# A change to a kernel

A Trainium2 kernel in raw Bass. Each change is traced through the code before it is run; then its result is given, and at the end why.

## The inputs

From the reference program:

~~~python
kernel_name = 'mk_conv_attn_hybrid_d2_conv_nchw256_r4_12e807'
~~~

The reference program's inputs, by name, type and shape:

~~~text
x: float32 [4, 64, 16, 16]
L0_conv_w1: float32 [16, 64]
L0_conv_gamma: float32 [16]
L0_conv_beta: float32 [16]
L0_conv_mean: float32 [16]
L0_conv_var: float32 [16]
L0_conv_w2: float32 [196, 16]
L0_conv_b2: float32 [196]
L0_conv_wp: float32 [64, 64]
L1_attn_Wq: float32 [64, 512]
L1_attn_Wk: float32 [64, 512]
L1_attn_Wv: float32 [64, 512]
L1_attn_Wo: float32 [512, 64]
L1_ffn_Wr: float32 [64, 8]
L1_ffn_br: float32 [8]
L1_ffn_W1: float32 [8, 64, 128]
L1_ffn_b1: float32 [8, 128]
L1_ffn_W2: float32 [8, 128, 64]
L1_ffn_b2: float32 [8, 64]
L1_ffn_gamma: float32 [64]
L1_ffn_beta: float32 [64]
~~~

## The kernel

This version passes the check below. Parts that the changes do not touch are left out, as marked.

~~~python
from contextlib import ExitStack
import concourse.bass as bass
from concourse import mybir
F32 = mybir.dt.float32
BF16 = mybir.dt.bfloat16
U32 = mybir.dt.uint32
ALU = mybir.AluOpType
ACT = mybir.ActivationFunctionType
AX = mybir.AxisListType
P = 128
B, C, H, W = 4, 64, 16, 16
HW = H * W
BH = B // 2
TOK = P
NS = HW // TOK
NT = BH * NS * 2
NQ = BH * NS
K = 7
PAD = K // 2
GC = 16
G = C // GC
CR = C // 4
QUAD = 32
GPAIR = QUAD // GC
HP = H // 2
WINR = K + 1
TAP0 = 2 * W - 1
TAPS = TAP0 + P + 1
EDGES = [*range(PAD), *range(W - PAD, W)]
YBLK = 4
WB = W // YBLK
YROWS = [(1, 1), (1, 2), (1, 3), None, (2, 1), (2, 2), (3, 1)]
PART1, PART2, PART3 = slice(0, 4 * CR), slice(4 * CR, 6 * CR), slice(6 * CR, 7 * CR)
BIAS0 = 7 * CR
GRP = C // 2
HEADS = 8
EXP = 8
FF = 128
TOPK = 2
CAPACITY = -(-B * HW * 5 // (4 * EXP))
EPS = 1e-5
BANK = 512
NBANK = 8
F_BN, F_MASK, F_W1, F_PICK = 0, 4, 6, 6 + 2 * CR
F_GROUP = F_PICK + 4 * CR
F_END = F_GROUP + P
C_ID, C_BLK, C_MEAN = 0, P, 2 * P
C_HALF = C_MEAN + 1
C_SIGN = C_HALF + B
C_OFFS = C_SIGN + B * TOPK
C_END = C_OFFS + B * TOPK
VPARTS, GPART = (slice(0, 2), slice(2, 5)), slice(5, HEADS)
WARM = {"start": 9, "stats": 2, "bands": 1, "norm1": 1, "scores": 3,
        "softmax": 2, "wo": 4, "z": 2, "m": 2, "output": 2, "norm2": 1, "routing0": 4, "routing1": 4}
CHUNKS = [
    ("gn0", "V"), ("gn1", "V"), ("y", "A"), ("x0", "A"), ("x1", "A"), ("x2", "A"), ("ys0", "V"), ("ys1", "V"), ("ys2", "V"), ("ys3", "V"), ("x3", "A"),
    ("w0", "V"), ("w1", "V"), ("w2", "A"), ("w3", "A"), ("w4", "V"), ("w5", "A"), ("w6", "V"), ("w7", "A"),
    ("t0", "O"), ("t1", "O"), ("t2", "O"), ("t3", "O"), ("d0", "V"), ("d1", "V"), ("d2", "V"), ("d3", "V"),
    ("gram", "V"), ("eT", "A"), ("gk0", "V"), ("gk1", "A"), ("gks", "V"), ("attn0", "A"), ("attn1", "A"), ("astat", "V"),
    ("o0", "O"), ("o1", "O"), ("o2", "O"), ("z0", "V"), ("z1", "A"), ("z2", "V"), ("z3", "A"), ("m", "V"), ("o3", "O"),
    ("t2T", "A"), ("fT", "A"), ("fsum", "V"), ("logits", "V"), ("loads", "V"),
    ("h0", "A"), ("h1", "A"), ("h2", "A"), ("h3", "A"), ("gates", "V"), ("h4", "A"), ("h5", "A"),
    ("h6", "A"), ("h7", "A"), ("ffn0", "V"), ("ffn1", "V"), ("ffn2", "V"), ("ffn3", "V"), ("nT0", "V"), ("nT1", "V"),
]
INDEX = {name: j for j, (name, _) in enumerate(CHUNKS)}
FIRST = [(t, k, l) for t in range(BH) for k in range(TOPK) for l in range(2)]
E_ACT = [("product", 0), ("product", 1), ("read", 0), ("root", 0), ("product", 2), ("read", 1), ("apply", 0), ("root", 1),
         ("product", 3), ("read", 2), ("apply", 1), ("root", 2), ("read", 3), ("apply", 2), ("root", 3), ("apply", 3)]
E_DVE = [("product", 0), ("product", 1), ("stats", 0), ("moments", 0), ("product", 2), ("invert", 0), ("shift", 0), ("stats", 1),
         ("apply", 0), ("moments", 1), ("product", 3), ("invert", 1), ("shift", 1), ("stats", 2), ("apply", 1), ("moments", 2),
         ("invert", 2), ("shift", 2), ("stats", 3), ("apply", 2), ("moments", 3), ("invert", 3), ("shift", 3), ("apply", 3)]
def reads_until(j):
    return sum(1 for _, r in CHUNKS[:j + 1] if r == CHUNKS[j][1])
def build(nc, d, out):
    with ExitStack() as ctx:
        def sb(name, shape, dt=F32):
            return ctx.enter_context(nc.sbuf_tensor(name, shape, dt))
        def sem(name):
            return ctx.enter_context(nc.semaphore(name))
        consts = sb("consts", [P, C_END])
        ident = consts[:, C_ID:C_ID + P]
        blk = consts[:, C_BLK:C_BLK + P]
        front = sb("front", [P, F_END])
        bnv = front[:, F_BN:F_BN + 4]
        mask = front[:, F_MASK:F_MASK + 2]
        w1d = front[:, F_W1:F_W1 + 2 * CR]
        ypick = front[:, F_PICK:F_PICK + 4 * CR].bitcast(BF16).rearrange("p (l r) -> p l r", l=2)
        group = front[:, F_GROUP:F_GROUP + P]
        meanw = consts[:, C_MEAN:C_MEAN + 1]
        half_of = consts[:, C_HALF:C_HALF + B]
        sign_of = consts[0:B, C_SIGN:C_SIGN + B * TOPK]
        offs_of = consts[0:B, C_OFFS:C_OFFS + B * TOPK]
        ones = sb("ones", [P, P])
        eps = sb("eps", [P, 1])
        zeros = sb("zeros", [P, BANK], BF16)
        bn_t = sb("bn_t", [P, 7])
        w2r = sb("w2r", [P, G * K * K])
        w2a = sb("w2a", [P, G * K * K], BF16)
        w2d = sb("w2d", [P, G * K * K])
        w2b = sb("w2b", [P, G * K * K], BF16)
        w2c = sb("w2c", [P, G, K, K], BF16)
        wpg = sb("wpg", [P, GPAIR, 2, C])
        wq = sb("wq", [P, HEADS, 2, C])
        wk = sb("wk", [P, HEADS * C])
        wvT = sb("wvT", [P, HEADS // 2, C])
        wo = sb("wo", [P, HEADS, C])
        wr = sb("wr", [P, EXP])
        br = sb("br", [1, EXP])
        fw1 = sb("fw1", [P, EXP, FF])
        fw2 = sb("fw2", [P, EXP, C])
        fb1T = sb("fb1T", [P, EXP])
        fb2 = sb("fb2", [P, EXP, C])
        gb = sb("gb", [P, 2])
        x = sb("x", [P, BH, HW])
        xp = sb("xp", [P, BH, H + 2 * PAD, W])
        xg = sb("xg", [P, 2 * HW])
        gst = sb("gst", [P, 6])
        gmv = sb("gmv", [P, 2])
        gd = sb("gd", [P, 4])
        gs = sb("gs", [P, 2])
        taps = sb("taps", [P, G, 1 + len(EDGES), TAPS], BF16)
        yf = sb("yf", [P, WB, 2, BH * HP])
        yr = sb("yr", [P, 2, WB, 2, BH * HP])
        yc = sb("yc", [P, W, 2, 2, BH * HP], BF16)
        xw = sb("xw", [P, BH, HP, P])
        wt = sb("wt", [P, 2, BH, HP, 2, G, W])
        dsb = sb("dsb", [P, GPAIR, BH, H, W])
        t = sb("t", [P, NT, C])
        e = sb("e", [P, NT, C])
        eT = sb("eT", [P, BH, HW])
        gram = sb("gram", [P, BH, P])
        gk = sb("gk", [P, BH, HEADS, C])
        a = sb("a", [P, HEADS, BH, C])
        ac = sb("ac", [P, HEADS, BH, C])
        asq = sb("asq", [P, HEADS, BH, C])
        amax = sb("amax", [P, HEADS, BH])
        ast = sb("ast", [P, 2, HEADS, BH])
        asc = sb("asc", [P, 2, HEADS, BH])
        wqs = sb("wqs", [P, HEADS])
        wks = sb("wks", [P, HEADS])
        ar = sb("ar", [P, HEADS, BH])
        prob = sb("prob", [P, HEADS, BH, C])
        rsum = sb("rsum", [P, HEADS, BH])
        wos = sb("wos", [P, HEADS, BH, C])
        z = sb("z", [P, 2, HEADS // 2, BH, C])
        m = sb("m", [P, BH, 2, C])
        t2 = sb("t2", [P, NT, C])
        t2T = sb("t2T", [P, BH, HW])
        f = sb("f", [P, NT, C])
        fT = sb("fT", [P, BH, HW])
        fsm = sb("fsm", [P, B])
        rt = sb("rt", [B, 3, EXP])
        rsc = sb("rsc", [B, EXP])
        rs = sb("rs", [B, 8])
        top = sb("top", [B, 8])
        topi = sb("topi", [B, 8], U32)
        pick = sb("pick", [B, TOPK], U32)
        etop = sb("etop", [B, TOPK])
        gdiag = sb("gdiag", [B, B * TOPK])
        gate = sb("gate", [P, B, TOPK])
        w1s = sb("w1s", [P, BH, TOPK, FF])
        w2s = sb("w2s", [P, B, TOPK, C])
        b2s = sb("b2s", [P, B, C])
        h = sb("h", [P, B, TOPK, HW])
        fb = sb("fb", [P, NT, C])
        u = sb("u", [P, NT, C])
        n = sb("n", [P, NT, C])
        res = sb("res", [P, BH, HW])
        norms = {k: (sb(k + "_st", [P, NT, 6]), sb(k + "_mv", [P, NT, 2]), sb(k + "_sd", [P, NT]), sb(k + "_nb", [P, NQ])) for k in "efn"}
        ps = ctx.enter_context(nc.psum_tensor("ps", [P, NBANK, BANK], F32))
        def bank(name):
            return ps[:, INDEX[name] % NBANK, :]
        written = sem("psum_written")
        read_v = sem("psum_read_by_vector")
        read_a = sem("psum_read_by_scalar")
        read_o = sem("psum_sums_read_by_scalar")
        v_seq = sem("vector_steps")
        dma = {k: sem("loaded_" + k) for k in ("const", "x", "xg", "front", "w2", "wp", "wq", "wk", "wv", "wo", "wr", "w_ffn", "fb1", "fb2", "gb", "br")}
        stored = sem("stored")
        const = {k: sem("made_" + k) for k in ("wq", "taps", "gram", "m", "xp", "ones", "eps", "zeros", "bias_rows")}
        made = {k: sem("done_" + k) for k in (
            "taps", "e", "wqs", "wks", "prob", "f", "gate", "w1s", "w2s", "b2s", "n", "bn_std", "e_g", "e_nb", "attn_in", "f_g", "n_g",
            "e_rs", "f_rs", "n_rs", "f_nb", "n_nb", "attn_out", "e_var", "e_std", "f_var", "f_std", "n_var", "n_std", "result",
            "tap_parts", "score_maxima", "scores_centred_g", "score_deviations_inverted", "scores_scaled_g", "row_sums_inverted",
            "wo_scaled_g", "residual_bias", "group_variances", "group_deviations", "products_read_by_scalar",
            "gram_read_by_scalar", "scores_squared", "score_variances", "score_deviations", "scores_scaled_v", "m_read_by_scalar",
            "exp_first", "row_sum_inverted", "scaled_first_softmax", "two_best", "exp_second", "gate_difference", "gate_tanh",
            "gate_rows", "choice", "channel_moments",
            "bn_scale_shift", "reduction_parts", "w2_first", "w2_rest", "w2_second", "group_scales", "wo_scaled_v", "score_sums")}
        block = ctx.enter_context(nc.Block())
        def wait_chunk(eng, name):
            eng.wait_ge(written, INDEX[name] + 1)
        def wait_read(eng, name):
            j = INDEX[name]
            eng.wait_ge({"V": read_v, "A": read_a, "O": read_o}[CHUNKS[j][1]], reads_until(j))
        def involution_reads(eng, copy, names, read):
            for name in names:
                wait_chunk(eng, name)
                src = bank(name)
                i = int(name[1:])
                if name[0] == "x":
                    t_, q = divmod(4 * i, HP)
                    copy(xw[:, t_, q:q + 4, :], src).then_inc(read, 1)
                else:
                    g, w0 = i % G, 8 * (i // G)
                    copy(wt[:, :, :, :, :, g, w0:w0 + 8].rearrange("p l t q r w -> p (l t q) r w"),
                         src.rearrange("p (w r q) -> p q r w", w=8, r=2)).then_inc(read, 1)
        def read_product(eng, copy, i, quads, done):
            t_, s = divmod(i, NS)
            wait_chunk(eng, f"d{i}")
            for q in quads:
                r = slice(q * QUAD, (q + 1) * QUAD)
                g = q * GPAIR % G
                ins = copy(dsb[r, :, t_, 8 * s:8 * s + 8, :].rearrange("p g h w -> p h g w"),
                           bank(f"d{i}")[r, :].rearrange("p (h g w) -> p h g w", h=8, g=G)[:, :, g:g + GPAIR, :])
            ins.then_inc(done, 1)
        def choices(eng):
            return [nc.values_load_multi_w_load_instructions(
                pick[b:b + 1, :], engines=[eng.engine], min_val=0, max_val=EXP - 1,
                skip_runtime_bounds_check_because="pick keeps the low three bits only, so it is below EXP")[1] for b in range(B)]
        def edge_taps(copy, v, done):
            w = EDGES[v - 1]
            lo, hi = max(0, PAD - w), min(K, W + PAD - w)
            at = TAP0 - PAD
            dst = taps[:, :, v, at:at + K * W].rearrange("p g (i j) -> p g i j", j=W)[:, :, :, lo:hi]
            copy(dst, w2c[:, :, :, lo:hi]).then_inc(done, 1)
        def high_half(ap):
            return ap.bitcast(BF16).rearrange("p (n two) -> p n two", two=2)[:, :, 1]
        @block.sync
        def _(sp):
            sp.dma_start(front[:, :], d["front"]).then_inc(dma["front"], 16)
            sp.dma_start(w2r[:, :], d["w2r"]).then_inc(dma["w2"], 16)
            sp.dma_start(x[:, :, :], d["x"].rearrange("(t u) c h w -> (u c) t (h w)", t=BH)).then_inc(dma["x"], 16)
            sp.dma_start(wpg[:, :, :, :], d["wpg"]).then_inc(dma["wp"], 16)
            for l in range(2):
                sp.dma_start(wk[l * C:(l + 1) * C, :], d["L1_attn_Wk"]).then_inc(dma["wk"], 16)
            sp.wait_ge(const["wq"], 1)
            for l in range(2):
                sp.dma_start(wq[l * C:(l + 1) * C, :, l, :], d["L1_attn_Wq"].rearrange("c (h e) -> c h e", h=HEADS)).then_inc(dma["wq"], 16)
            sp.dma_start(wvT[:, :, :], d["wvT"]).then_inc(dma["wv"], 16)
            sp.dma_start(fb1T[:, :], d["b1T"]).then_inc(dma["fb1"], 16)
            for l in range(2):
                sp.dma_start(wo[l * C:(l + 1) * C, :, :], d["L1_attn_Wo"].rearrange("(e h) j -> e h j", h=HEADS)).then_inc(dma["wo"], 16)
            for l in range(2):
                sp.dma_start(gb[l * C:(l + 1) * C, 0:1], d["L1_ffn_gamma"].rearrange("(c o) -> c o", o=1)).then_inc(dma["gb"], 16)
                sp.dma_start(gb[l * C:(l + 1) * C, 1:2], d["L1_ffn_beta"].rearrange("(c o) -> c o", o=1)).then_inc(dma["gb"], 16)
            for l in range(2):
                sp.dma_start(fw1[l * C:(l + 1) * C, :, :], d["L1_ffn_W1"].rearrange("e c f -> c e f")).then_inc(dma["w_ffn"], 16)
            sp.dma_start(fw2[:, :, :], d["L1_ffn_W2"].rearrange("e f j -> f e j")).then_inc(dma["w_ffn"], 16)
            for i in range(BH):
                sp.wait_ge(made["result"], i + 1)
                sp.dma_start(out.rearrange("(t u) c h w -> (u c) t (h w)", t=BH)[:, i, :], res[:, i, :]).then_inc(stored, 16)
            sp.wait_ge(stored, 16 * BH)
        @block.gpsimd
        def _(pool):
            def zero(ap, name):
                return pool.memset(ap, 0.0).then_inc(const[name], 1)
            zero(xp[:, :, 0:PAD, :], "xp")
            zero(xp[:, :, PAD + H:, :], "xp")
            zero(taps[:, 0:G // 2, :, :], "taps")
            zero(wq[:, :, :, :], "wq")
# ... lines 262 to 271 left out
            def wide(v):
                return v.unsqueeze(3).to_broadcast([P, GPART.stop - GPART.start, BH, C])
# ... lines 274 to 280 left out
            pool.tensor_tensor(wos[:, GPART, :, :], wo[:, GPART, :].unsqueeze(2).to_broadcast([P, GPART.stop - GPART.start, BH, C]),
                               wide(rsum[:, GPART, :]), ALU.mult).then_inc(made["wo_scaled_g"], 1)
            pool.wait_ge(made["f"], NQ)
            pool.wait_ge(made["f_g"], NQ)
            for i in range(BH):
                pool.wait_ge(made["b2s"], i + 1)
                pool.tensor_tensor(fb[:, 4 * i:4 * i + 4, :].rearrange("p (s l) c -> p s (l c)", s=NS), f[:, 4 * i:4 * i + 4, :].rearrange("p (s l) c -> p s (l c)", s=NS),
                                   b2s[:, 2 * i:2 * i + 2, :].rearrange("p l c -> p (l c)").unsqueeze(1).to_broadcast([P, NS, P]), ALU.add).then_inc(made["residual_bias"], 1)
        @block.scalar
        def _(act):
# ... lines 291 to 293 left out
            def copy(dst, src):
                return act.activation(dst, src, ACT.Copy)
            def root(k, i):
                _, mv, sd, _ = norms[k]
                act.wait_ge(made[k + "_var"], i + 1)
                act.activation(sd[:, 2 * i:2 * i + 2], mv[:, 2 * i:2 * i + 2, 1], ACT.Sqrt, bias=eps[:, :]).then_inc(made[k + "_std"], 1)
            def apply(k, dst, src, i):
                _, _, sd, nb = norms[k]
                j = 2 * i + 1
                act.wait_ge(made[k + "_nb"], i + 1)
                act.activation(dst[:, j, :], src[:, j, :], ACT.Identity, scale=sd[:, j:j + 1], bias=nb[:, i:i + 1]).then_inc(made[k + "_g"], 1)
            def read_input(i):
                act.wait_ge(made["attn_in"], i + 1)
                copy(t[:, 2 * i:2 * i + 2, :], bank(f"t{i}")[:, 0:P]).then_inc(read_o, 1)
            def read_output(i):
                act.wait_ge(made["attn_out"], i + 1)
                copy(t2[:, 2 * i:2 * i + 2, :], bank(f"o{i}")[:, 0:P]).then_inc(read_o, 1)
# ... lines 311 to 365 left out
            copy(m[C:, :, 1, :], bank("m")[C:, 0:BH * C].rearrange("p (t j) -> p t j", t=BH)).then_inc(made["m_read_by_scalar"], 1)
            for i in range(NQ):
                read_output(i)
            root("f", 0)
# ... lines 370 to 377 left out
            act.wait_ge(dma["gb"], 64)
            wait_chunk(act, "t2T")
            act.activation(t2T[:, :, :], bank("t2T"), ACT.Identity, bias=gb[:, 1:2]).then_inc(read_a, 1)
            wait_read(act, "logits")
            act.activation(rt[:, 0, :], bank("logits")[0:B, 0:EXP], ACT.Exp, bias=rs[:, 0:1], accum_out=rs[:, 1:2]).then_inc(made["exp_first"], 1)
            wait_chunk(act, "fT")
            copy(fT[:, :, :], bank("fT")).then_inc(read_a, 1)
            act.wait_ge(made["scaled_first_softmax"], 1)
            act.activation(rt[:, 2, :], rt[:, 1, :], ACT.Exp, accum_out=rs[:, 3:4]).then_inc(made["exp_second"], 1)
# ... lines 387 to 408 left out
        def _(dve):
            steps = [0]
            def mark(ins):
                steps[0] += 1
                ins.then_inc(v_seq, 1)
            def after_mark():
                dve.wait_ge(v_seq, steps[0])
            def link(ins):
                mark(ins)
                after_mark()
            def newton(cases):
                for r, _, tmp in cases:
                    ins = dve.tensor_tensor(tmp, r, r, ALU.mult)
                link(ins)
                for _, v, tmp in cases:
                    ins = dve.scalar_tensor_tensor(tmp, tmp, -0.5, v, ALU.mult, ALU.mult)
                link(ins)
                for r, _, tmp in cases:
                    ins = dve.scalar_tensor_tensor(r, tmp, 1.5, r, ALU.add, ALU.mult)
                link(ins)
            counted = {}
            def stats(k, src, i):
                for j in (2 * i, 2 * i + 1):
                    ins = dve.bn_stats(norms[k][0][:, j, :], src[:, j, :])
                mark(ins)
                counted[k, i] = steps[0]
            def moments(k, i):
                st, mv, _, _ = norms[k]
                dve.wait_ge(v_seq, counted[k, i])
                dve.bn_aggr(mv[:, 2 * i, :], st[:, 2 * i, :])
                dve.bn_aggr(mv[:, 2 * i + 1, :], st[:, 2 * i + 1, :]).then_inc(made[k + "_var"], 1)
            def invert(k, i):
                sd = norms[k][2][:, 2 * i:2 * i + 2]
                dve.wait_ge(made[k + "_std"], i + 1)
                dve.reciprocal(sd, sd).then_inc(made[k + "_rs"], 1)
            def shift(k, i):
                _, mv, sd, nb = norms[k]
                j = 2 * i + 1
                dve.wait_ge(made[k + "_var"], i + 1)
                dve.wait_ge(made[k + "_rs"], i + 1)
                dve.scalar_tensor_tensor(nb[:, i:i + 1], mv[:, j, 0:1], -1.0, sd[:, j:j + 1], ALU.mult, ALU.mult).then_inc(made[k + "_nb"], 1)
            def apply(k, dst, src, i, tiles=1):
                _, mv, sd, _ = norms[k]
                dve.wait_ge(made[k + "_var"], i + 1)
                dve.wait_ge(made[k + "_rs"], i + 1)
                for j in range(2 * i, 2 * i + tiles):
                    ins = dve.tensor_scalar(dst[:, j, :], src[:, j, :], mv[:, j, 0:1], sd[:, j:j + 1], ALU.subtract, ALU.mult)
                ins.then_inc(made[k], 1)
            def add_output(i):
                dve.wait_ge(made["residual_bias"], i // NS + 1)
                wait_chunk(dve, f"ffn{i}")
                dve.tensor_tensor(u[:, 2 * i:2 * i + 2, :].rearrange("p i c -> p (i c)"), bank(f"ffn{i}")[:, 0:P],
                                  fb[:, 2 * i:2 * i + 2, :].rearrange("p i c -> p (i c)"), ALU.add).then_inc(read_v, 1)
# ... lines 462 to 544 left out
            def wide(v, part):
                return v[:, part, :].unsqueeze(3).to_broadcast([P, part.stop - part.start, BH, C])
            def row_sums(part):
                return dve.reduce_sum(rsum[:, part, :], prob[:, part, :, :], AX.X)
            def invert_sums(part):
                dve.reciprocal(rsum[:, part, :], rsum[:, part, :]).then_inc(made["row_sums_inverted"], 1)
            def scale_wo(part):
                return dve.tensor_tensor(wos[:, part, :, :], wo[:, part, :].unsqueeze(2).to_broadcast([P, part.stop - part.start, BH, C]),
                                         wide(rsum, part), ALU.mult).then_inc(made["wo_scaled_v"], 1)
# ... lines 554 to 597 left out
            for step, i in (stats, 0), (stats, 1), (moments, 0), (stats, 2), (moments, 1), (stats, 3), (invert, 0), (moments, 2), (shift, 0), \
# ... lines 599 to 604 left out
                else:
                    step("f", i)
            wait_chunk(dve, "fsum")
            dve.tensor_tensor(fsm[:, :].rearrange("p (t l) -> p t l", l=2), bank("fsum")[:, 0:BH].unsqueeze(2).to_broadcast([P, BH, 2]),
                              half_of.rearrange("p (t l) -> p t l", l=2), ALU.mult).then_inc(read_v, 1)
            wait_chunk(dve, "logits")
            dve.tensor_reduce(rs[:, 0:1], bank("logits")[0:B, 0:EXP], AX.X, ALU.max, negate=True).then_inc(read_v, 1)
            dve.wait_ge(made["exp_first"], 1)
            dve.reciprocal(rs[:, 2:3], rs[:, 1:2]).then_inc(made["row_sum_inverted"], 1)
            wait_chunk(dve, "loads")
            dve.tensor_scalar(rsc[:, :], bank("loads")[0:B, 0:EXP], float(HW) / CAPACITY, 1.0, ALU.mult, ALU.max).then_inc(read_v, 1)
            wait_read(dve, "loads")
            link(dve.reciprocal(rsc[:, :], rsc[:, :]))
            dve.scalar_tensor_tensor(rt[:, 1, :], rt[:, 0, :], rs[:, 2:3], rsc[:, :], ALU.mult, ALU.mult).then_inc(made["scaled_first_softmax"], 1)
# ... lines 619 to 637 left out
            wait_chunk(dve, "gates")
            dve.tensor_copy(gate[:, :, :].rearrange("p b k -> p (b k)"), bank("gates")[:, 0:B * TOPK]).then_inc(read_v, 1)
            wait_read(dve, "gates")
            dve.wait_ge(dma["fb2"], 16)
            for i in range(BH):
                bs = (2 * i, 2 * i + 1)
                for b in bs:
                    for k in range(TOPK):
                        dve.tensor_scalar(w2s[:, b, k, :].unsqueeze(1), fw2[:, bass.ds(chosen[b][k], 1), :], gate[:, b, k:k + 1], None, ALU.mult).then_inc(made["w2s"], 1)
                for b in bs:
                    ins = dve.tensor_scalar(b2s[:, b, :].unsqueeze(1), fb2[:, bass.ds(chosen[b][0], 1), :], gate[:, b, 0:1], None, ALU.mult)
                link(ins)
                for b in bs:
                    ins = dve.scalar_tensor_tensor(b2s[:, b, :].unsqueeze(1), fb2[:, bass.ds(chosen[b][1], 1), :], gate[:, b, 1:2], b2s[:, b, :].unsqueeze(1), ALU.mult, ALU.add)
                ins.then_inc(made["b2s"], 1)
            def result(i):
                wait_read(dve, "t2T")
                dve.wait_ge(dma["gb"], 64)
                wait_chunk(dve, f"nT{i}")
                dve.scalar_tensor_tensor(res[:, i, :], bank(f"nT{i}")[:, 0:HW], gb[:, 0:1], t2T[:, i, :], ALU.mult, ALU.add).then_inc(made["result"], 1)
            for step, i in (add_output, 0), (stats, 0), (add_output, 1), (moments, 0), (stats, 1), (add_output, 2), (moments, 1), (invert, 0), (stats, 2), \
                    (shift, 0), (invert, 1), (apply, 0), (add_output, 3), (moments, 2), (shift, 1), (stats, 3), (apply, 1), \
                    (invert, 2), (moments, 3), (shift, 2), (apply, 2), (invert, 3), (shift, 3), (apply, 3):
                if step is add_output:
                    add_output(i)
                elif step is stats:
                    wait_read(dve, f"ffn{i}")
                    stats("n", u, i)
                elif step is apply:
                    apply("n", n, u, i)
                else:
                    step("n", i)
            for i in range(BH):
                result(i)
        @block.tensor
        def _(pe):
            def begin(name):
                j = INDEX[name]
                if j >= NBANK:
                    wait_read(pe, CHUNKS[j - NBANK][0])
                return bank(name)
            def mm(dst, lhsT, rhs, start=True, stop=True):
                return pe.matmul(dst, lhsT, rhs, start=start, stop=stop)
            def keep_warm(name, n):
                dst = begin(name)
                for _ in range(n):
                    mm(dst, zeros[:, 0:P], zeros[:, :])
            pe.wait_ge(const["zeros"], 1)
            keep_warm("gn0", WARM["start"])
            pe.wait_ge(dma["front"], 16)
            pe.wait_ge(made["group_scales"], 2)
            for t_ in range(BH):
                mm(begin(f"gn{t_}")[:, 0:2], group[t_ * C:(t_ + 1) * C, :], gs[t_ * C:(t_ + 1) * C, :]).then_inc(written, 1)
            keep_warm("y", WARM["stats"])
            dst = begin("y")
            for t_ in range(BH):
                wait_read(pe, f"gn{t_}")
                for j in range(YBLK):
                    ins = mm(dst[2 * CR * j:2 * CR * (j + 1), t_ * HW // YBLK:(t_ + 1) * HW // YBLK], w1d, xp[:, t_, PAD:PAD + H, WB * j:WB * (j + 1)])
            ins.then_inc(written, 1)
            def windows(i):
                dst = begin(f"x{i}")
                for j in range(4):
                    t_, q = divmod(4 * i + j, HP)
                    ins = pe.transpose(dst[:, j * P:(j + 1) * P], xp[:, t_, 2 * q:2 * q + WINR, :], ident)
                ins.then_inc(written, 1)
            def spread(src, rows, done=False):
                for j in range(YBLK):
                    blk_ = slice(2 * CR * j, 2 * CR * (j + 1))
                    for l in range(2):
                        ins = mm(bank(f"ys{j}")[rows, 0:HW].rearrange("p (v o l q) -> p v o l q", v=WB, o=2, l=2)[:, :, :, l, :],
                                 ypick[blk_, l, 0:rows.stop - rows.start], high_half(src[blk_, :]).rearrange("p (v o q) -> p v o q", v=WB, o=2))
                    if done:
                        ins.then_inc(written, 1)
            y_parts = [yf[:, :, :, :].rearrange("p w r q -> p (w r q)"), *(yr[:, k, :, :, :].rearrange("p w r q -> p (w r q)") for k in range(2))]
            pe.wait_ge(const["xp"], 2)
            pe.wait_ge(dma["const"], 16)
            windows(0)
            wait_read(pe, "y")
            for j in range(YBLK):
                begin(f"ys{j}")
            spread(y_parts[0], PART1)
            windows(1)
            pe.wait_ge(made["reduction_parts"], 1)
            spread(y_parts[1], PART2)
            windows(2)
            pe.wait_ge(made["reduction_parts"], 2)
            spread(y_parts[2], PART3, True)
            windows(3)
            keep_warm("w0", WARM["bands"])
            pe.wait_ge(made["taps"], 1 + len(EDGES))
            for half in range(2):
                wait_read(pe, f"ys{2 * half + 1}")
                dsts = [begin(f"w{G * half + g}") for g in range(G)]
                for g in range(G):
                    for w in range(8 * half, 8 * half + 8):
                        v = EDGES.index(w) + 1 if w in EDGES else 0
                        for r in range(2):
                            at = TAP0 - W * r - w
                            c0 = ((w - 8 * half) * 2 + r) * 2 * BH * HP
                            ins = mm(dsts[g][:, c0:c0 + 2 * BH * HP], taps[:, g, v, at:at + P], yc[:, w, r, :, :])
                    ins.then_inc(written, 1)
            for i in range(NQ):
                t_, s = divmod(i, NS)
                mm(begin(f"t{i}")[:, 0:P], x[:, t_, s * TOK:(s + 1) * TOK], ident, True, False).then_inc(written, 1)
            wait_read(pe, "w6")
            wait_read(pe, "w7")
            def group_product(i):
                t_, s = divmod(i, NS)
                dst = begin(f"d{i}")
                for j in range(4):
                    q = 4 * s + j
                    for l in range(2):
                        ins = mm(dst[l * C:(l + 1) * C, j * P:(j + 1) * P], xw[:, t_, q, l * C:(l + 1) * C], wt[:, l, t_, q, :, :, :])
                ins.then_inc(written, 1)
            def project(i):
                t_, s = divmod(i, NS)
                wait_read(pe, f"d{i}")
                pe.wait_ge(made["products_read_by_scalar"], i + 1)
                for g in range(GPAIR):
                    ins = mm(bank(f"t{i}")[:, 0:P], dsb[:, g, t_, 8 * s:8 * s + 8, :], wpg[:, g, :, :], False, g == GPAIR - 1)
                ins.then_inc(made["attn_in"], 1)
            group_product(0)
            pe.wait_ge(dma["wp"], 16)
            for i in range(1, NQ):
                group_product(i)
                project(i - 1)
            project(NQ - 1)
            gram_, eT_ = begin("gram"), begin("eT")
            for i in range(NQ):
                t_, s = divmod(i, NS)
                pe.wait_ge(made["e"], i + 1)
                pe.wait_ge(made["e_g"], i + 1)
                last = mm(gram_[:, t_ * P:(t_ + 1) * P], e[:, 2 * i:2 * i + 2, :], e[:, 2 * i:2 * i + 2, :], s == 0, s == NS - 1)
                if i == NQ - 1:
                    last.then_inc(written, 1)
                ins = pe.transpose(eT_[:, i * P:(i + 1) * P], e[:, 2 * i:2 * i + 2, :], ident)
                if i == NQ - 1:
                    ins.then_inc(written, 1)
                if i < NQ - 2:
                    keep_warm("gk0", WARM["norm1"])
            pe.wait_ge(dma["wk"], 32)
            wait_read(pe, "gram")
            pe.wait_ge(made["gram_read_by_scalar"], 1)
            for i in range(2):
                dst = begin(f"gk{i}")
                for t_ in range(BH):
                    ins = mm(dst[:, t_ * HEADS // 2 * C:(t_ + 1) * HEADS // 2 * C], gram[:, t_, :], wk[:, i * HEADS // 2 * C:(i + 1) * HEADS // 2 * C])
                ins.then_inc(written, 1)
            dst = begin("gks")
            pe.wait_ge(made["wks"], 1)
            for t_ in range(BH):
                ins = mm(dst[:, t_ * HEADS:(t_ + 1) * HEADS], gram[:, t_, :], wks[:, :])
            ins.then_inc(written, 1)
            pe.wait_ge(dma["wq"], 32)
            for i in range(2):
                wait_read(pe, f"gk{i}")
                dst = begin(f"attn{i}")
                for q in range(HEADS // 2):
                    hd = i * HEADS // 2 + q
                    ins = mm(dst[:, q * P:(q + 1) * P], wq[:, hd, :, :], gk[:, :, hd, :])
                ins.then_inc(written, 1)
            for i in range(2):
                pe.wait_ge(made["scores_squared"], i + 1)
                keep_warm("astat", WARM["scores"])
            dst = begin("astat")
            pe.wait_ge(made["score_sums"], 1)
            mm(dst[:, 0:4 * HEADS], blk, ast[:, :, :, :]).then_inc(written, 1)
            wait_read(pe, "t3")
            for i, (name, count) in enumerate((("score_variances", 1), ("score_deviations_inverted", 1), ("prob", 1))):
                pe.wait_ge(made[name], count)
                mm(begin(f"o{i}")[:, 0:P], ident, t[:, 2 * i:2 * i + 2, :], True, False).then_inc(written, 1)
                keep_warm("z0", WARM["softmax"])
            dsts = [begin(f"z{j}") for j in range(4)]
            for hd in range(HEADS):
                if hd == VPARTS[1].start:
                    keep_warm("m", WARM["wo"])
                for j, part in enumerate(VPARTS):
                    if hd == part.start:
                        pe.wait_ge(made["wo_scaled_v"], j + 1)
                if hd == GPART.start:
                    pe.wait_ge(made["wo_scaled_g"], 1)
                for l in range(2):
                    r = slice(l * C, (l + 1) * C)
                    for t_ in range(BH):
                        c0 = (hd % 4 // 2 * BH + t_) * C
                        o = slice(hd % 2 * C, hd % 2 * C + C)
                        ins = mm(dsts[hd // 4 * 2 + l][o, c0:c0 + C], prob[r, hd, t_, :], wos[r, hd, t_, :])
                    if hd % 4 == 3:
                        ins.then_inc(written, 1)
            keep_warm("m", WARM["z"])
            pe.wait_ge(dma["wv"], 16)
            dst = begin("m")
            for i in range(HEADS // 2):
                if i % 2 == 0:
                    wait_read(pe, f"z{i}")
                    wait_read(pe, f"z{i + 1}")
                for l in range(2):
                    ins = mm(dst[l * C:(l + 1) * C, 0:BH * C], wvT[:, i, :], z[:, l, i, :, :], i == 0, i == HEADS // 2 - 1)
            ins.then_inc(written, 1)
            keep_warm("fsum", WARM["m"])
            wait_read(pe, "eT")
            wait_read(pe, "m")
            pe.wait_ge(made["m_read_by_scalar"], 1)
            for i in range(NQ):
                t_, s = divmod(i, NS)
                if i == NQ - 1:
                    mm(begin(f"o{i}")[:, 0:P], ident, t[:, 2 * i:2 * i + 2, :], True, False).then_inc(written, 1)
                mm(bank(f"o{i}")[:, 0:P], eT[:, t_, s * TOK:(s + 1) * TOK], m[:, t_, :, :], False, True).then_inc(made["attn_out"], 1)
            dst = begin("t2T")
            for i in range(NQ):
                wait_read(pe, f"o{i}")
                ins = pe.transpose(dst[:, i * P:(i + 1) * P], t2[:, 2 * i:2 * i + 2, :], ident)
                if i == NQ - 1:
                    ins.then_inc(written, 1)
                keep_warm("fsum", WARM["output"])
            fT_, fsum_ = begin("fT"), begin("fsum")
            for i in range(NQ):
                t_, s = divmod(i, NS)
                pe.wait_ge(made["f"], i + 1)
                pe.wait_ge(made["f_g"], i + 1)
                last = pe.transpose(fT_[:, i * P:(i + 1) * P], f[:, 2 * i:2 * i + 2, :], ident)
                if i == NQ - 1:
                    last.then_inc(written, 1)
                ins = mm(fsum_[:, t_:t_ + 1], f[:, 2 * i:2 * i + 2, :], meanw, s == 0, s == NS - 1)
                if i == NQ - 1:
                    ins.then_inc(written, 1)
                else:
                    keep_warm("logits", WARM["norm2"])
            dst = begin("logits")[0:B, 0:EXP]
            pe.wait_ge(const["ones"], 1)
            pe.wait_ge(dma["br"], 16)
            mm(dst, ones[0:1, 0:B], br[:, :], True, False)
            pe.wait_ge(dma["wr"], 32)
            wait_read(pe, "fsum")
            mm(dst, fsm[:, :], wr[:, :], False, True).then_inc(written, 1)
            dst = begin("loads")[0:B, 0:EXP]
            pe.wait_ge(made["row_sum_inverted"], 1)
            wait_read(pe, "logits")
            mm(dst, rs[:, 2:3].to_broadcast([B, B]), rt[:, 0, :]).then_inc(written, 1)
            for i in range(2):
                pe.wait_ge(made[("scaled_first_softmax", "two_best")[i]], 1)
                keep_warm("h0", WARM["routing%d" % i])
            wait_read(pe, "fT")
            for i, (t_, k, l) in enumerate(FIRST):
                r = slice(l * C, (l + 1) * C)
                if i == 4:
                    dst = begin("gates")[:, 0:B * TOPK]
                    pe.wait_ge(made["gate_rows"], 1)
                    mm(dst, ones[0:B, :], gdiag[:, :]).then_inc(written, 1)
                pe.wait_ge(made["w1s"], i + 1)
                mm(begin(f"h{i}")[:, 0:HW], w1s[r, t_, k, :], fT[r, t_, :]).then_inc(written, 1)
            for i in range(NQ):
                t_, s = divmod(i, NS)
                dst = begin(f"ffn{i}")
                wait_read(pe, f"h{4 * t_ + 3}")
                pe.wait_ge(made["w2s"], 4 * (t_ + 1))
                for l in range(2):
                    b = 2 * t_ + l
                    for k in range(TOPK):
                        ins = mm(dst[:, l * C:(l + 1) * C], h[:, b, k, s * TOK:(s + 1) * TOK], w2s[:, b, k, :], k == 0, k == TOPK - 1)
                ins.then_inc(written, 1)
            for i in range(BH):
                dst = begin(f"nT{i}")
                for s in range(NS):
                    j = NS * i + s
                    pe.wait_ge(made["n"], j + 1)
                    pe.wait_ge(made["n_g"], j + 1)
                    ins = pe.transpose(dst[:, s * P:(s + 1) * P], n[:, 2 * j:2 * j + 2, :], ident)
                ins.then_inc(written, 1)
NAMES = ["x", "L1_attn_Wq", "L1_attn_Wk", "L1_attn_Wo", "L1_ffn_Wr", "L1_ffn_br", "L1_ffn_W1",
         "L1_ffn_W2", "L1_ffn_b2", "L1_ffn_gamma", "L1_ffn_beta"]
def shape_constants(np):
    c = np.zeros((P, C_END), np.float32)
    p = np.arange(P)
    c[:, C_ID:C_ID + P] = np.eye(P)
    c[:, C_BLK:C_BLK + P] = (p[:, None] // C == p[None, :] // C) / (C * C)
    c[:, C_MEAN] = 1.0 / HW
    c[:, C_HALF:C_HALF + B] = p[:, None] // C == np.arange(B)[None, :] % 2
    for b in range(B):
        c[b, C_SIGN + TOPK * b:C_SIGN + TOPK * (b + 1)] = [0.5, -0.5]
        c[b, C_OFFS + TOPK * b:C_OFFS + TOPK * (b + 1)] = 0.5
    return c
def front_layout(np, w1, gamma, beta, mean, var, w2, b2, wp):
    f = np.zeros((P, F_END), np.float32)
    for i, v in enumerate((gamma, beta, mean, var)):
        f[:, F_BN + i] = np.tile(v, 2 * YBLK)
    w2r = np.zeros((P, G * K * K), np.float32)
    for j, row in enumerate(YROWS):
        if row is not None:
            r = slice(CR * j, CR * (j + 1))
            w2r[r] = w2.T
            f[r, F_MASK:F_MASK + 2] = [-(row[1] > 1), -(row[1] > 2)]
    for i in range(3):
        w2r[BIAS0 + i] = b2
        f[BIAS0 + i, F_MASK:F_MASK + 2] = [-(i > 0), -(i > 1)]
    pick = np.zeros((P, 2, 4 * CR), np.uint16)
    for l in range(2):
        f[l * C:(l + 1) * C, F_W1 + l * CR:F_W1 + (l + 1) * CR] = w1.T
        for j in range(YBLK):
            for k in range(3):
                pick[np.arange(CR) + (2 * j + l) * CR, l, np.arange(CR) + CR * k] = 0x3F80
    f[:, F_PICK:F_PICK + 4 * CR] = pick.reshape(P, 8 * CR).view(np.float32)
    p = np.arange(P)
    f[:, F_GROUP:F_GROUP + P] = (p[:, None] % C == (p // C * GRP + p % C // 2)[None, :]) * -0.5
    wpg = np.zeros((2, GPAIR, GC * 2, GPAIR, 2, C), np.float32)
    for l in range(2):
        for half in range(2):
            for g in range(GPAIR):
                wpg[l, half, GC * g:GC * (g + 1), g, l, :] = wp[:, QUAD * half + GC * g:QUAD * half + GC * (g + 1)].T
    return f, w2r, wpg.reshape(P, GPAIR, 2, C)
def kernel(**inputs):
    import numpy as np
    import concourse.bacc as bacc
    from concourse.bass_utils import run_bass_kernel_spmd
    nc = bacc.Bacc("TRN2", target_bir_lowering=False, num_devices=1)
    packed = {k: np.asarray(v) for k, v in inputs.items()}
    arrays = {"in_" + k: np.ascontiguousarray(packed[k]) for k in NAMES}
    arrays["in_front"], arrays["in_w2r"], arrays["in_wpg"] = front_layout(np, *(packed["L0_conv_" + k] for k in ("w1", "gamma", "beta", "mean", "var", "w2", "b2", "wp")))
    arrays["in_wvT"] = np.ascontiguousarray(packed["L1_attn_Wv"].T.reshape(HEADS // 2, P, C).transpose(1, 0, 2))
    arrays["in_b1T"] = np.ascontiguousarray(packed["L1_ffn_b1"].T)
    arrays["in_consts"] = shape_constants(np)
    dram = {k[3:]: nc.dram_tensor(k, v.shape, F32, kind="ExternalInput").ap() for k, v in arrays.items()}
    out = nc.dram_tensor("out", (B, C, H, W), F32, kind="ExternalOutput").ap()
    build(nc, dram, out)
    r = run_bass_kernel_spmd(nc, [arrays], core_ids=[0])
    return r.results[0]["out"]
~~~

## The check

Each version is built for the chip and then run in the instruction-level simulator with its race detector on. The run must end, and the outputs must be finite and agree with the reference within bounds. A version can fail by a data race, a semaphore race, a deadlock, NaN or inf, wrong values, a read of memory that it has not written, or a refusal by the build. The simulator fills memory that was never written with NaN and refuses most reads of bytes that still belong to an earlier tile. The race detector takes semaphore waits and drains, with what follows from them, as order. Queue order serves between TensorE's matmuls and transposes, except in the row-tile case below; on another engine it does not order a compute instruction's write after an earlier compute instruction's read, whatever the distance. It also counts as data races, when nothing orders them, two engines on one PSUM bank and 32-partition quadrant, reads included; two matmuls from different row tiles of one tiling mode into one bank and quadrant; and two Pool instructions in which different Q7 cores both read or both write the same 16 partitions, the cores being counted from each operand's start partition. A wait on an engine's compute instruction covers its earlier compute instructions. Most reads of SBUF or PSUM bytes last written under another tensor's name are refused, padding included.

## Change 1, to the kernel above

~~~diff
--- before.py
+++ after.py
@@ -58,7 +58,7 @@
     ("t0", "O"), ("t1", "O"), ("t2", "O"), ("t3", "O"), ("d0", "V"), ("d1", "V"), ("d2", "V"), ("d3", "V"),
     ("gram", "V"), ("eT", "A"), ("gk0", "V"), ("gk1", "A"), ("gks", "V"), ("attn0", "A"), ("attn1", "A"), ("astat", "V"),
     ("o0", "O"), ("o1", "O"), ("o2", "O"), ("z0", "V"), ("z1", "A"), ("z2", "V"), ("z3", "A"), ("m", "V"), ("o3", "O"),
-    ("t2T", "A"), ("fT", "A"), ("fsum", "V"), ("logits", "V"), ("loads", "V"),
+    ("t2T", "A"), ("fsum", "V"), ("fT", "A"), ("logits", "V"), ("loads", "V"),
     ("h0", "A"), ("h1", "A"), ("h2", "A"), ("h3", "A"), ("gates", "V"), ("h4", "A"), ("h5", "A"),
     ("h6", "A"), ("h7", "A"), ("ffn0", "V"), ("ffn1", "V"), ("ffn2", "V"), ("ffn3", "V"), ("nT0", "V"), ("nT1", "V"),
 ]
@@ -835,7 +835,7 @@
                 for l in range(2):
                     ins = mm(dst[l * C:(l + 1) * C, 0:BH * C], wvT[:, i, :], z[:, l, i, :, :], i == 0, i == HEADS // 2 - 1)
             ins.then_inc(written, 1)
-            keep_warm("fsum", WARM["m"])
+            keep_warm("fT", WARM["m"])
             wait_read(pe, "eT")
             wait_read(pe, "m")
             pe.wait_ge(made["m_read_by_scalar"], 1)
@@ -850,18 +850,18 @@
                 ins = pe.transpose(dst[:, i * P:(i + 1) * P], t2[:, 2 * i:2 * i + 2, :], ident)
                 if i == NQ - 1:
                     ins.then_inc(written, 1)
-                keep_warm("fsum", WARM["output"])
+                keep_warm("fT", WARM["output"])
             fT_, fsum_ = begin("fT"), begin("fsum")
             for i in range(NQ):
                 t_, s = divmod(i, NS)
                 pe.wait_ge(made["f"], i + 1)
                 pe.wait_ge(made["f_g"], i + 1)
+                ins = mm(fsum_[:, t_:t_ + 1], f[:, 2 * i:2 * i + 2, :], meanw, s == 0, s == NS - 1)
+                if i == NQ - 1:
+                    ins.then_inc(written, 1)
                 last = pe.transpose(fT_[:, i * P:(i + 1) * P], f[:, 2 * i:2 * i + 2, :], ident)
                 if i == NQ - 1:
                     last.then_inc(written, 1)
-                ins = mm(fsum_[:, t_:t_ + 1], f[:, 2 * i:2 * i + 2, :], meanw, s == 0, s == NS - 1)
-                if i == NQ - 1:
-                    ins.then_inc(written, 1)
                 else:
                     keep_warm("logits", WARM["norm2"])
             dst = begin("logits")[0:B, 0:EXP]
~~~

### Trace

1. Hunks in order.
 - `CHUNKS`: `("fsum", "V")` moves to index 45 and `("fT", "A")` to 46. Banks become fsum 45 % 8 = 5 and fT 46 % 8 = 6, and the `written` targets become 46 and 47.
 - `keep_warm("fsum", WARM["m"])` becomes `keep_warm("fT", ...)`.
 - `keep_warm("fsum", WARM["output"])` becomes `keep_warm("fT", ...)`.
 - In the TensorE f loop the fsum matmul and its increment move ahead of the fT transpose and its increment. The `else` now follows the transpose's `if`.

2. Index check. gram is 27, astat 34, o0 to o2 are 35 to 37, z0 to z3 are 38 to 41, m is 42, o3 is 43, t2T is 44. Then come fsum 45, fT 46, logits 47, loads 48, h0 to h3 49 to 52, gates 53, h4 54. `reads_until` counts only entries of the same reader. Between t2T and logits only one "V" and one "A" trade places, so the V sequence m, fsum, logits and the A sequence t2T, fT, h0 keep their ordinals. All `read_v` and `read_a` thresholds stay as they were.

3. First keep_warm. Does it overwrite a live bank? `begin("fT")` has j = 46, so it runs `wait_read(pe, CHUNKS[38][0])`, which is z0, and returns bank 6. The old fsum call had the same j, wait and bank. The 2 matmuls write zeros over bank 6 after z0 was copied out. m is bank 2, o0 to o3 are banks 3, 4, 5, 3, and t2T is bank 4, so nothing pending lives in bank 6.

4. Second keep_warm, inside the t2T loop at i = 0, 1, 3. It is bank 6 again, with the same satisfied wait. The partial t2T transposes are in bank 4 and stay intact.

5. `fT_, fsum_ = begin("fT"), begin("fsum")`. `begin("fsum")` has j = 45 and waits on chunk 37, o2, reader "O": four t chunks plus o0, o1, o2 gives `read_o` at 7. The t2T loop has already run `wait_read(pe, f"o{i}")` up to o3, which needs 8. Bank 5 is therefore free of ScalarE reads before the fsum matmul writes it.

6. The f loop by hand.
 - i = 0: waits `made["f"]` and `made["f_g"]` at 1, fsum column 0 in bank 5 with start True, transpose to bank 6 columns 0:128, then keep_warm of logits (j = 47, waits z1, bank 7).
 - i = 1: fsum column 0, start False, accumulates.
 - i = 2: column 1, start True.
 - i = 3: column 1 accumulates and `written` rises to 46; the transpose fills bank 6 columns 384:512 and `written` rises to 47. No keep_warm runs, as before, since the `else` still means i < 3.

7. Does start True at i = 2 spoil column 0? The Trainium skill's PSUM page says such a matmul clears the bits of the bank, not the data, and column 0 is finished by then. At i = 1 its bit is still set, because the transpose and the warm matmuls between go to banks 6 and 7. Bank 5's old o2 data in other columns is never read: VectorE takes only `bank("fsum")[:, 0:BH]`.

8. Does zero-filling matter to fT now that its bank was warmed? Four transposes cover columns 0:512 completely. Should a transpose add where a bit is set, it adds to zeros; should it overwrite, the result is equal.

9. Does each reader's target match the new increment order? VectorE's `wait_chunk(dve, "fsum")` needs 46, given by the fsum matmul of i = 3. Meanwhile the last transpose may run, but in bank 6 while VectorE reads bank 5: no conflict of bank and quadrant. ScalarE's `wait_chunk(act, "fT")` needs 47, given by the last transpose. Had the increments kept the old order, VectorE would have been released by the transpose; the swapped lines prevent that.

10. Later tenants. `begin("gates")`, j = 53, bank 5, now waits on fsum, read by VectorE; that is the engine that read bank 5. `begin("h4")`, j = 54, bank 6, waits on fT through `read_a`, the engine that read bank 6. Both were also waited earlier: `wait_read(pe, "fsum")` before the logits matmul and `wait_read(pe, "fT")` before the FIRST loop. ffn3 (61) and nT0 (62) still wait on gates and h4.

11. Circular waits? VectorE's fsum read feeds `mm(dst, fsm[:, :], wr[:, :], ...)`. ScalarE takes logits first, then fT, and TensorE needs fT only after logits and loads. Nothing before `written` 47 waits on either reader of fsum or fT, so no cycle arises through those reads. `fT[r, t_, :]` is read only after its copy.

12. Omitted lines 370 to 377, 387 to 408 and 619 to 637 are not touched by the diff; whether they name fT or fsum cannot be seen. Any use through `INDEX` would follow the swap.

13. Weighing: bank, reader, increment order and wait move together. The riskiest new access is VectorE's read of bank 5 while the last transpose may still run; it is closed by `wait_chunk(dve, "fsum")` at 46 with the fsum increment now first, and by fT lying in bank 6. The forecast is a pass.

Verdict before the run: it passes the check (chance of passing: 95 in 100).

### Result

The version passed the check. It also gave the right result on a Trainium2 chip.

## Why change 1 passed

A near version deadlocked:

~~~text
DeadlockException: Deadlock detected!
simulate(): machine quiescent with 33 timeline(s) still parked — deadlock:
  core 0 I-104: parked on SemWait { wait: SyncWait { sync_type: semaphore, id: 136, ant_name: Some("done_f"), wait_mode: sem_ge_imm, wait_value: Some(4), wait_reg: None }, receive_overhead_ns: 8 }
  core 0 I-1277: parked on SemWait { wait: SyncWait { sync_type: semaphore, id: 103, ant_name: Some("psum_sums_read_by_scalar"), wait_mode: sem_ge_imm, wait_value: Some(7), wait_reg: None }, receive_overhead_ns: 29 }
[cut]
~~~

From that version to this one:

~~~diff
--- before.py
+++ after.py
@@ -836,5 +836,5 @@
                     ins = mm(dst[l * C:(l + 1) * C, 0:BH * C], wvT[:, i, :], z[:, l, i, :, :], i == 0, i == HEADS // 2 - 1)
             ins.then_inc(written, 1)
-            keep_warm("fsum", WARM["m"])
+            keep_warm("fT", WARM["m"])
             wait_read(pe, "eT")
             wait_read(pe, "m")
@@ -851,5 +851,5 @@
                 if i == NQ - 1:
                     ins.then_inc(written, 1)
-                keep_warm("fsum", WARM["output"])
+                keep_warm("fT", WARM["output"])
             fT_, fsum_ = begin("fT"), begin("fsum")
             for i in range(NQ):
~~~

The easiest place to break was the warm-up before the `attn_out` matmuls. `begin` adds `wait_read(pe, CHUNKS[j - NBANK][0])`, so a warm-up waits for the previous tenant of its bank. After the swap fsum is chunk 45 and its predecessor is 37, o2; fT is 46 and its predecessor is 38, z0.

`keep_warm("fT", WARM["m"])` therefore waits on z0's read, which `wait_read(pe, f"z{i}")` in the m loop has already required. It adds no new wait on later TensorE work.

In the near version `keep_warm("fsum", WARM["m"])` waits for o2's read, the seventh on `read_o` (t0 to t3, o0 to o2). ScalarE's `read_output(2)` first needs `made["attn_out"]` at 3, incremented by matmuls that TensorE issues only after that warm-up. The message's wait on `psum_sums_read_by_scalar` for 7 fits; I-1277 is likely this TensorE wait, and I-104, parked on `done_f` for 4, likely Pool downstream.

The rule comes from the code: a wait must not depend on an increment later in the same engine's program. The second warm-up with fsum stands after those matmuls, so by the code it would not block alone (not run).

The trace in hindsight. The forecast was right. Step 3 decided it, by giving chunk 38, z0, as the warm-up's wait; yet it asked only about overwriting a live bank. Step 5 derived o2 and 7 for fsum without noting that the same wait at the earlier warm-up would be circular, and step 13 ranked the bank 5 read as riskiest instead.

Step 4 is incomplete: "at i = 0, 1, 3" leaves out i = 2, where the warm-up also runs, with the same wait. The recounted indices, banks and thresholds agree with the code.

The simulator result settles the doubt of step 12 about left-out lines for the check. The chip gave the right result too.

To carry over. When chunks in a rotating PSUM order are swapped, recompute which earlier chunk each early `begin` or warm-up waits on. Check that its read does not need a matmul issued later on TensorE.
